# Finer readiness semaphores for the mask-product operands, a reordered mask lookahead, and a split first load of x

A Trainium2 kernel in raw Bass, reviewed for correctness before it was run.

## The reference

~~~python
import numpy as np
import jax
import jax.numpy as jnp
def _softmax(x, axis=-1):
    return jax.nn.softmax(x, axis=axis)
def _gelu(x):
    return jax.nn.gelu(x, approximate=True)
def _silu(x):
    return jax.nn.silu(x)
def _sigmoid(x):
    return jax.nn.sigmoid(x)
def _layernorm(x, axis=-1, eps=1e-05):
    m = jnp.mean(x, axis=axis, keepdims=True)
    v = jnp.var(x, axis=axis, keepdims=True)
    return (x - m) / jnp.sqrt(v + eps)
def _scatter_add(tgt, idx, src, axis=0):
    return tgt.at[idx].add(src)
def _segment_sum(src, seg, n):
    return jax.ops.segment_sum(src, seg, n)
kernel_name = 'mk_adj_preln_d2_adj_r2_3ff606'
def setup_inputs(seed: int=0):
    np.random.seed(seed)
    _w = jnp.asarray
    def _rec_inputs():
        import jax
        import jax.numpy as jnp
        _gk = jax.random.key(seed)
        x = -0.0002928 + 1 * jax.random.normal(jax.random.fold_in(_gk, 1), (4096, 128), jnp.float32)
        _w = (1.0 + jnp.arange(4096, dtype=jnp.float32)) ** (-0.5)
        _w = _w / _w.mean()
        _pij = jnp.clip(0.000488281 * _w[:, None] * _w[None, :], 0.0, 1.0)
        _a = jax.random.uniform(jax.random.fold_in(_gk, 2), (4096, 4096)) < _pij
        _a = jnp.logical_or(_a, jnp.eye(4096, dtype=bool))
        _af = _a.astype(jnp.float32)
        _af = _af * jax.random.uniform(jax.random.fold_in(_gk, 3), (4096, 4096), jnp.float32, 0.05, 1)
        adj = _af
        return (x, adj)
    x, adj = _rec_inputs()
    def _L0_gnn_setup():
        import jax, jax.numpy as jnp
        import numpy as np
        N, D_IN, D_OUT = (8192, 128, 128)
        key = jax.random.key(seed)
        k1, k2, k3, k4 = jax.random.split(key, 4)
        x = jax.random.normal(k1, (N, D_IN), dtype=jnp.float32)
        adj = jax.random.uniform(k2, (N, N), dtype=jnp.float32)
        W = jax.random.normal(k3, (D_IN, D_OUT), dtype=jnp.float32) / np.sqrt(D_IN)
        b = jax.random.normal(k4, (D_OUT,), dtype=jnp.float32) * 0.01
        return {'x': x, 'adj': adj, 'W': W, 'b': b}
    _L0_gnn_all = _L0_gnn_setup()
    _L0_gnn_in = {k: v for k, v in _L0_gnn_all.items() if k in ('W', 'b')}
    del _L0_gnn_all
    def _L1_gnn_setup():
        import jax, jax.numpy as jnp
        import numpy as np
        N, H, HEADS = (2048, 128, 3)
        ALPHA = 0.2
        NEG_INF = -9000000000000000.0
        def _sign_adj(key, n, density):
            k1, k2 = jax.random.split(key)
            mask = jax.random.uniform(k1, (n, n)) < density
            sign = jnp.where(jax.random.uniform(k2, (n, n)) < 0.5, -1.0, 1.0)
            adj = jnp.where(mask, sign, 0.0).astype(jnp.float32)
            idx = jnp.arange(n)
            return adj.at[idx, idx].set(1.0)
        def _gru_cell(x, hstate, Wih, Whh, bih, bhh):
            gi = x @ Wih.T + bih
            gh = hstate @ Whh.T + bhh
            ir, iz, inn = jnp.split(gi, 3, axis=1)
            hr, hz, hn = jnp.split(gh, 3, axis=1)
            r = jax.nn.sigmoid(ir + hr)
            z = jax.nn.sigmoid(iz + hz)
            n = jnp.tanh(inn + r * hn)
            return (1.0 - z) * n + z * hstate
        def _gat_head(h, node_adj, edge_adj, W, a):
            hW = h @ W
            hp = (node_adj > 0).astype(hW.dtype) @ hW
            hm = (node_adj < 0).astype(hW.dtype) @ hW
            e_plus = jax.nn.leaky_relu(jnp.concatenate([hp, hm], axis=1) @ a, ALPHA)[:, 0]
            e_minus = jax.nn.leaky_relu(jnp.concatenate([hm, hp], axis=1) @ a, ALPHA)[:, 0]
            att = jnp.where(edge_adj > 0, e_plus[None, :], NEG_INF)
            att = jnp.where(edge_adj < 0, e_minus[None, :], att)
            att = jax.nn.softmax(att, axis=1)
            return att * edge_adj @ hW
        key = jax.random.key(seed)
        ks = jax.random.split(key, 16)
        std = 0.01
        gain = 1.414
        return {'h': jax.random.normal(ks[0], (N, H), jnp.float32), 'node_adj': _sign_adj(ks[1], N, 0.005), 'edge_adj': _sign_adj(ks[2], N, 0.005), 'gat_W': jax.random.normal(ks[3], (HEADS, H, H), jnp.float32) * (gain / np.sqrt(H, dtype=np.float32)), 'gat_a': jax.random.normal(ks[4], (HEADS, 2 * H, 1), jnp.float32) * 0.1, 'edge_Wih': jax.random.normal(ks[5], (3 * H, H), jnp.float32) * std, 'edge_Whh': jax.random.normal(ks[6], (3 * H, H), jnp.float32) * std, 'edge_bih': jnp.zeros((3 * H,), jnp.float32), 'edge_bhh': jnp.zeros((3 * H,), jnp.float32), 'node_Wih': jax.random.normal(ks[7], (3 * H, H), jnp.float32) * std, 'node_Whh': jax.random.normal(ks[8], (3 * H, H), jnp.float32) * std, 'node_bih': jnp.zeros((3 * H,), jnp.float32), 'node_bhh': jnp.zeros((3 * H,), jnp.float32)}
    _L1_gnn_all = _L1_gnn_setup()
    _L1_gnn_in = {k: v for k, v in _L1_gnn_all.items() if k in ('gat_W', 'gat_a', 'edge_Wih', 'edge_Whh', 'edge_bih', 'edge_bhh', 'node_Wih', 'node_Whh', 'node_bih', 'node_bhh')}
    del _L1_gnn_all
    return {'x': x, 'adj': adj, 'L0_gnn_W': _L0_gnn_in['W'], 'L0_gnn_b': _L0_gnn_in['b'], 'L1_gnn_gat_W': _L1_gnn_in['gat_W'], 'L1_gnn_gat_a': _L1_gnn_in['gat_a'], 'L1_gnn_edge_Wih': _L1_gnn_in['edge_Wih'], 'L1_gnn_edge_Whh': _L1_gnn_in['edge_Whh'], 'L1_gnn_edge_bih': _L1_gnn_in['edge_bih'], 'L1_gnn_edge_bhh': _L1_gnn_in['edge_bhh'], 'L1_gnn_node_Wih': _L1_gnn_in['node_Wih'], 'L1_gnn_node_Whh': _L1_gnn_in['node_Whh'], 'L1_gnn_node_bih': _L1_gnn_in['node_bih'], 'L1_gnn_node_bhh': _L1_gnn_in['node_bhh']}
def reference(x, adj, L0_gnn_W, L0_gnn_b, L1_gnn_gat_W, L1_gnn_gat_a, L1_gnn_edge_Wih, L1_gnn_edge_Whh, L1_gnn_edge_bih, L1_gnn_edge_bhh, L1_gnn_node_Wih, L1_gnn_node_Whh, L1_gnn_node_bih, L1_gnn_node_bhh):
    import jax
    import jax.numpy as jnp
    def _L0_gnn_ref(x, adj, W, b):
        import jax, jax.numpy as jnp
        import numpy as np
        N, D_IN, D_OUT = (8192, 128, 128)
        support = jnp.matmul(x, W)
        out = jnp.matmul(adj, support) + b
        return jax.nn.relu(out)
    def _L1_gnn_ref(h, node_adj, edge_adj, gat_W, gat_a, edge_Wih, edge_Whh, edge_bih, edge_bhh, node_Wih, node_Whh, node_bih, node_bhh):
        import jax, jax.numpy as jnp
        import numpy as np
        N, H, HEADS = (2048, 128, 3)
        ALPHA = 0.2
        NEG_INF = -9000000000000000.0
        def _sign_adj(key, n, density):
            k1, k2 = jax.random.split(key)
            mask = jax.random.uniform(k1, (n, n)) < density
            sign = jnp.where(jax.random.uniform(k2, (n, n)) < 0.5, -1.0, 1.0)
            adj = jnp.where(mask, sign, 0.0).astype(jnp.float32)
            idx = jnp.arange(n)
            return adj.at[idx, idx].set(1.0)
        def _gru_cell(x, hstate, Wih, Whh, bih, bhh):
            gi = x @ Wih.T + bih
            gh = hstate @ Whh.T + bhh
            ir, iz, inn = jnp.split(gi, 3, axis=1)
            hr, hz, hn = jnp.split(gh, 3, axis=1)
            r = jax.nn.sigmoid(ir + hr)
            z = jax.nn.sigmoid(iz + hz)
            n = jnp.tanh(inn + r * hn)
            return (1.0 - z) * n + z * hstate
        def _gat_head(h, node_adj, edge_adj, W, a):
            hW = h @ W
            hp = (node_adj > 0).astype(hW.dtype) @ hW
            hm = (node_adj < 0).astype(hW.dtype) @ hW
            e_plus = jax.nn.leaky_relu(jnp.concatenate([hp, hm], axis=1) @ a, ALPHA)[:, 0]
            e_minus = jax.nn.leaky_relu(jnp.concatenate([hm, hp], axis=1) @ a, ALPHA)[:, 0]
            att = jnp.where(edge_adj > 0, e_plus[None, :], NEG_INF)
            att = jnp.where(edge_adj < 0, e_minus[None, :], att)
            att = jax.nn.softmax(att, axis=1)
            return att * edge_adj @ hW
        dn = jnp.diag(node_adj)
        de = jnp.diag(edge_adj)
        idx = jnp.arange(node_adj.shape[0])
        node_adj_norm = node_adj.at[idx, idx].add(-dn)
        edge_adj_norm = edge_adj.at[idx, idx].add(-de)
        node_support = node_adj_norm @ h
        edge_output = _gru_cell(node_support, h, edge_Wih, edge_Whh, edge_bih, edge_bhh)
        edge_support = _gat_head(h, node_adj_norm, edge_adj_norm, gat_W[0], gat_a[0])
        for i in range(1, HEADS):
            edge_support = edge_support + _gat_head(h, node_adj_norm, edge_adj_norm, gat_W[i], gat_a[i])
        edge_support = edge_support / HEADS
        node_output = _gru_cell(edge_support, h, node_Wih, node_Whh, node_bih, node_bhh)
        return de[:, None] * edge_output + dn[:, None] * node_output
    h = jnp.maximum(_layernorm(x, axis=-1), 0.0)
    x = x + _L0_gnn_ref(h, adj, L0_gnn_W, L0_gnn_b)
    h = jnp.maximum(_layernorm(x, axis=-1), 0.0)
    x = x + _L1_gnn_ref(h, adj, adj, L1_gnn_gat_W, L1_gnn_gat_a, L1_gnn_edge_Wih, L1_gnn_edge_Whh, L1_gnn_edge_bih, L1_gnn_edge_bhh, L1_gnn_node_Wih, L1_gnn_node_Whh, L1_gnn_node_bih, L1_gnn_node_bhh)
    return x
_drawn_inputs = setup_inputs
def setup_inputs(seed=0):
    import zlib
    import numpy as np
    out = dict(_drawn_inputs(seed))
    spreads = {'L1_gnn_edge_bih': (0.0, 0.401),
     'L1_gnn_edge_bhh': (0.0, 0.788),
     'L1_gnn_node_bih': (0.0, 0.397),
     'L1_gnn_node_bhh': (0.0, 0.671)}
    factors = {'L0_gnn_b': 8.0,
     'L1_gnn_gat_W': 8.0,
     'L1_gnn_gat_a': 8.0,
     'L1_gnn_edge_Wih': 3.137,
     'L1_gnn_edge_Whh': 6.045,
     'L1_gnn_node_Wih': 8.0,
     'L1_gnn_node_Whh': 5.888}
    for name, (base, spread) in spreads.items():
        noise = np.random.default_rng([zlib.crc32(name.encode()), seed]).standard_normal(out[name].shape)
        drawn = base * np.exp(spread * noise) if base else spread * noise
        out[name] = jnp.asarray(drawn.astype(out[name].dtype))
    for name, factor in factors.items():
        out[name] = (out[name] * factor).astype(out[name].dtype)
    return out
~~~

## The kernel before

This version passed the check below.

Parts that the change does not touch are left out, as marked.

~~~python
from contextlib import ExitStack
import concourse.bass as bass
from concourse import mybir
from concourse.bass import ds
F32 = mybir.dt.float32
BF16 = mybir.dt.bfloat16
FP8 = mybir.dt.float8e4
U8 = mybir.dt.uint8
U32 = mybir.dt.uint32
I32 = mybir.dt.int32
ALU = mybir.AluOpType
ACT = mybir.ActivationFunctionType
AX = mybir.AxisListType
P = 128
N = 4096
NT = N // P
CH = 512
NC = N // CH
QT = CH // P
HEADS = 3
EPS = 1e-5
ALPHA = 0.2
# ... lines 23 to 25 left out
ROUNDS = 4
RT = NT // ROUNDS
RG = RT // GRP1
GRP = 4
NG = NT // GRP
DEN_AT = 10
AHEAD = 9
RING = 4
CODE_STEP, CODE_ZERO = 80.0, 128.0
POS_CODE, NEG_CODE = CODE_ZERO + CODE_STEP, CODE_ZERO - CODE_STEP
POS_BITS, POS_VALUE = 0x40404040, 2.0
NEG_BITS, NEG_VALUE = 0x20202020, 0.125
WIN = 6
WIDTH = 140
KG = HEADS * WIN
RMAX = bass.bass_isa.ReduceOp.max
LN2 = 0.6931471805599453
MASKS = 4
HUGE = 1e30
COARSE = 1e6
WIDE_OWN = 2 + NT * (2 + 2 * HEADS) + 1 + NT * 2 * HEADS * 2 + HEADS
SIGNED_OWN = 2 * NG + 3 * NT * HEADS
OWN4 = 6
OWN1 = 1 + 2 * QT + 5 + QT + NG1
class Chain:
    def __init__(self, eng, sem, idle):
        self.eng, self.sem, self.idle, self.at = eng, sem, idle, 0
    def stand(self):
        self.eng.sem_inc(self.idle, 1)
    def step(self, ins, wait=True):
        ins.then_inc(self.sem, 1)
# ... lines 57 to 59 left out
def build(nc, ins, out):
    ctx = ExitStack()
    with ctx:
        def sb(name, shape, dt):
            return ctx.enter_context(nc.sbuf_tensor(name, shape, dt))
        def sem(name):
            return ctx.enter_context(nc.semaphore(name))
        h_dram = nc.dram_tensor("h_scratch", (NC, P, QT * P), F32)
        hT_dram = nc.dram_tensor("hT_scratch", (NC, P, CH), F32)
        guard_dram = nc.dram_tensor("guard_scratch", (HEADS, N), F32)
        rden_dram = nc.dram_tensor("rden_scratch", (HEADS, N), F32)
        big = sb("big", [P, NT * N], U8)
        codes8 = big[:, :].rearrange("p (n t j) -> p n t j", n=NT, t=NT)
        code32 = big[:, :].bitcast(U32).rearrange("p (n t j) -> p n t j", n=NT, t=NT)
        x1 = sb("x1", [P, NT, P], F32)
        S = sb("S", [P, NT, P], F32)
        ring1 = sb("ring1", [P, RING1, GRP1, CH], F32)
# ... lines 77 to 84 left out
        V = sb("V", [P, 2 * HEADS], F32)
# ... lines 86 to 91 left out
        rows = sb("rows", [HEADS * NT, 2, P], F32)
        masks = S[:, :, :].bitcast(FP8).rearrange("p t j -> p (t j)").rearrange("p (b t j) -> p b t j", b=MASKS, t=NT)
        masks32 = S[:, :, :].bitcast(U32).rearrange("p t j -> p (t j)").rearrange("p (b t j) -> p b t j", b=MASKS, t=NT)
        r1 = ring1[:, :, :, :].rearrange("p a b c -> p (a b c)")
        mvW = r1[:, 0:2 * NT * KG * 3 // 2].bitcast(BF16).rearrange("p (s t c) -> p s t c", s=2, t=NT)
        tt = r1[:, 2304:2304 + NT * KG]
        mm = r1[:, 3072:3072 + NT * KG]
        t2 = wsum[:, :, :].rearrange("p t c -> p (t c)")
        ww = gx[:, :, :].rearrange("p a b -> p (a b)")[:, 0:NT * KG]
        mvU = sb("mvU", [P, 2, NT, 21], BF16)
        place = [0]
# ... lines 103 to 149 left out
        any_bits = bits_flat.bitcast(U32).rearrange("p (n t j) -> p n t j", n=QT, t=GRP1)
        is_wide, is_signed = tops[0:1, 72:73].bitcast(I32), tops[0:1, 73:74].bitcast(I32)
        stats = small[:, 0:NT * 6].rearrange("p (t s) -> p t s", t=NT)
        mv = small[:, 192:192 + NT * 2].rearrange("p (t s) -> p t s", t=NT)
        sd = small[:, 256:288]
        sq = small[:, 288:320]
        rstd = small[:, 320:352]
        u6 = vecs[:, 0:NT * 6].rearrange("p (t s) -> p t s", t=NT)
        scores = vecs[:, NT * 6:NT * 13].rearrange("p (t s) -> p t s", t=NT)
        kept = vecs[:, NT * 13:NT * 16].rearrange("p (t s) -> p t s", t=NT)
        guard = vecs[:, NT * 16:NT * 19]
        rden = vecs[:, NT * 19:NT * 22]
        caps = guard.rearrange("p (t k) -> p t k", t=NT)
        nguard = vecs[:, NT * 22:NT * 25]
        OUT = (0, 6)
        bank = [ctx.enter_context(nc.psum_tensor(f"bank{i}", [P, CH], F32)) for i in range(8)]
        xin_done = [sem(f"xin_done{i}") for i in range(ROUNDS)]
        w0_in = sem("w0_in")
        consts_in = sem("consts_in")
        const_ready = sem("const_ready")
        v_done = sem("v_done")
        v_ready = sem("v_ready")
        dve_own = sem("dve_own")
        dve_idle, pe_idle, pool_idle = sem("dve_idle"), sem("pe_idle"), sem("pool_idle")
        var_ready = sem("var_ready")
        sqrt_ready = sem("sqrt_ready")
        g0_ready = sem("g0_ready")
        g0T_done = sem("g0T_done")
        g0T_ready = sem("g0T_ready")
        S_done = sem("S_done")
        S_ready = sem("S_ready")
        a1_in = [sem(f"a1_in{i}") for i in range(RING1)]
        a1_used_pe = sem("a1_used_pe")
        a1_used_act = sem("a1_used_act")
        sgn_ready = sem("sgn_ready")
        code_ready = sem("code_ready")
        oT_ready = sem("oT_ready")
        o_nat = sem("o_nat")
        h_ready = sem("h_ready")
        h_stored = sem("h_stored")
        hT_done = sem("hT_done")
        hT_ready = sem("hT_ready")
        hT_stored = sem("hT_stored")
        u_done = sem("u_done")
        u_ready = sem("u_ready")
        diag_ready = sem("diag_ready")
        mv_ready = sem("mv_ready")
        mask_ready = sem("mask_ready")
        mask_used = sem("mask_used")
        sums_taken = sem("sums_taken")
        late_in = sem("late_in")
        a4_clean = sem("a4_clean")
        tile_done = sem("tile_done")
        arg4_ready = sem("arg4_ready")
        e_ready = sem("e_ready")
        w_ready = sem("w_ready")
        guard_stored = sem("guard_stored")
        h_in = sem("h_in")
        hT_in = sem("hT_in")
        sup_taken = sem("sup_taken")
        nn_taken = sem("nn_taken")
        es_done = sem("es_done")
        es_ready = sem("es_ready")
        gate_done = sem("gate_done")
        ni_done = sem("ni_done")
# ... lines 215 to 229 left out
        all_ext = sem("all_ext")
        arg_ready = sem("arg_ready")
        exp_ready = sem("exp_ready")
        nat_ready = sem("nat_ready")
        rows_done = sem("rows_done")
# ... lines 235 to 240 left out
        gdiag_ready, g_spread, ng0_ready, ng0_in = sem("gdiag_ready"), sem("g_spread"), sem("ng0_ready"), sem("ng0_in")
        arg_neg_ready, exp_neg_ready = sem("arg_neg_ready"), sem("exp_neg_ready")
        neg_own = sem("neg_own")
        neg_found, neg_reduced, neg_known = sem("neg_found"), sem("neg_reduced"), sem("neg_known")
# ... lines 245 to 249 left out
        wide_sum = sem("wide_sum")
        wide_total = sem("wide_total")
        wide_rows = sem("wide_rows")
        wide_stored = sem("wide_stored")
        wide_done = sem("wide_done")
        signed_own = sem("signed_own")
        x_v = ins["x"].rearrange("(t p) d -> p t d", p=P)
        out_v = out.rearrange("(c q p) d -> c p q d", p=P, q=QT)
        aT_v = ins["adjT"]
        block = ctx.enter_context(nc.Block())
        @block.sync
        def _(sp):
            def load_x(i):
                part = slice(i * RT, (i + 1) * RT)
                sp.dma_start(x1[:, part, :], x_v[:, part, :]).then_inc(xin_done[i], 16)
            def load1(jc, g):
                sp.dma_start(ring1[:, g % RING1, :, :], aT_v[jc, :, g * GRP1:(g + 1) * GRP1, :])\
                  .then_inc(a1_in[g % RING1], 16)
            load_x(0)
            sp.dma_start(w0[:, :], ins["L0_gnn_W"]).then_inc(w0_in, 16)
            load_x(1)
            load1(0, 0)
            load_x(2)
            load1(0, 1)
            load_x(3)
            load1(0, 2)
            sp.dma_start(b0[:, :], ins["L0_gnn_b"].rearrange("(p o) -> p o", o=1)).then_inc(consts_in, 16)
            sp.dma_start(wT[:, :, :], ins["gat_WT"].rearrange("k e d -> e k d")).then_inc(consts_in, 16)
            sp.dma_start(av[:, :], ins["gat_a"]).then_inc(consts_in, 16)
            load1(0, 3)
            sp.dma_start(dg, ins["diag"]).then_inc(xdg_in, 16)
            def steady(jc, groups):
                for g in range(groups):
                    sp.wait_ge(a1_used_pe, jc * NG1 + (g + 1))
                    sp.wait_ge(a1_used_act, jc * NG1 + (g + 1))
                    ahead = g + RING1
                    if ahead < NG1:
# ... lines 287 to 311 left out
            with sp.If(wide > 0):
                sp.wait_ge(wide_done, 1)
                sp.dma_start(ngB[:, 0:HEADS, :], guard_dram[:, 0:CH].partition_broadcast(P)).then_inc(ng0_in, 16)
                sp.wait_ge(ng0_in, 16)
                sp.sem_inc(ng0_ready, HEADS)
                for g in range(RING):
                    load4(0, g, g)
# ... lines 319 to 330 left out
            def store_rows():
                sp.wait_ge(rows_ready, 1)
                with sp.If(wide > 0):
                    sp.sem_inc(sp_idle, 1)
                with sp.Else():
                    for s, dst in enumerate((guard_dram, rden_dram)):
# ... lines 337 to 363 left out
        def _(pe):
# ... lines 365 to 433 left out
            project(NC)
            def mask_products(moving, cols, turn0, sides):
                depth = MASKS // sides
                with pe.Fori(0, NT // depth) as i:
                    for b in range(depth):
                        n = i * depth + (turn0 + b)
                        pe.wait_ge(mask_ready, n + 1)
                        pe.wait_ge(sums_taken, n + (MASKS + 1 - depth))
                        pe.sem_inc(pe_idle, 1)
                        for s in range(sides):
                            for it in range(NT):
                                last = nc.tensor.matmul(bank[b][:, 0:cols], masks[:, b * sides + s, it, :],
                                                        moving[:, s, it, :], start=(s == 0 and it == 0),
                                                        stop=(s == sides - 1 and it == NT - 1))
                        last.then_inc(mask_used, 1)
            pe.wait_ge(neg_known, 1)
            negatives = pe.value_load(any_neg, min_val=0, max_val=1)
            with pe.If(negatives > 0):
                pe.wait_ge(mv_ready, 1)
                mask_products(mvU, 21, 0, 2)
            with pe.Else():
                pe.wait_ge(mv_ready, 1)
                mask_products(mvU, 21, 0, 1)
            with pe.If(negatives > 0):
                pe.wait_ge(mv_ready, 2)
                mask_products(mvW, KG * 3, NT, 2)
            with pe.Else():
                pe.wait_ge(mv_ready, 2)
                mask_products(mvW, KG * 3, NT, 1)
            def a4_support(c, it):
                g, r = it // GRP, it % GRP
                if r == 0:
                    pe.wait_ge(a4_clean, c * NG + (g + 1))
                if it == 0 and not (isinstance(c, int) and c == 0):
                    pe.wait_ge(sup_taken, c)
                nc.tensor.matmul(bank[3][:, :], h[:, it, :], a4[:, g % RING, r, :], start=(it == 0), stop=(it == NT - 1))
            def tile(c, it):
                first = isinstance(c, int) and c == 0
                if not first:
                    a4_support(c, it)
                elif it + AHEAD < NT:
                    a4_support(c, it + AHEAD)
                for k in range(HEADS):
                    pe.wait_ge(w_ready, c * (NT * HEADS) + (6 + it * HEADS + k + 1))
                    if it == 0 and not first:
                        pe.wait_ge(nn_taken, c * HEADS + (k + 1 - HEADS))
# ... lines 480 to 503 left out
            with pe.Else():
                pe.wait_ge(h_in, 16)
                pe.wait_ge(sums_taken, MASKS + 2 * NT)
                for it in range(AHEAD - 3):
                    a4_support(0, it)
# ... lines 509 to 559 left out
        def _(act):
# ... lines 561 to 634 left out
            negatives = act.value_load(any_neg, min_val=0, max_val=1)
            act.wait_ge(arg_ready, 1)
            nc.scalar.activation(ww, t2, ACT.Exp).then_inc(exp_ready, 1)
            with act.If(negatives > 0):
                act.wait_ge(arg_neg_ready, 1)
                nc.scalar.activation(ww, t2, ACT.Exp).then_inc(exp_neg_ready, 1)
            with act.Else():
                act.sem_inc(act_idle, 1)
            act.wait_ge(flags_ready, 1)
            wide = act.value_load(is_wide, min_val=0, max_val=1)
            with act.If(wide > 0):
# ... lines 646 to 658 left out
                act.wait_ge(wide_stored, 32 * HEADS * NC)
                act.sem_inc(wide_done, 1)
            with act.Else():
                for k in range(HEADS):
# ... lines 663 to 698 left out
            def act_chunk(c, e=None):
                for it in range(NT):
                    exponentials(c, it)
                    if e is not None:
                        after(e, it)
                    elif it == DEN_AT + 1:
                        act.wait_ge(arg_ready, 2)
                        nc.scalar.activation(ww, tt, ACT.Exp).then_inc(exp_ready, 1)
            act.wait_ge(hb_ready, 1)
            act_chunk(0)
            with act.Fori(1, NC) as c:
                act_chunk(c, c)
            for it in range(NT):
                after(NC, it, last_chunk=True)
            act.wait_ge(out_stored, 16 + 16 * NC)
        @block.vector
        def _(dve):
            own, no = Chain(dve, dve_own, dve_idle), Chain(dve, neg_own, dve_idle)
            dve.sem_inc(code_ready, 2)
            own.step(nc.vector.memset(any_bits, 0))
            def stats_of_x(i):
                dve.wait_ge(xin_done[i], 16)
                for t in range(i * RT, (i + 1) * RT):
                    own.step(nc.vector.bn_stats(stats[:, t, :], x1[:, t, :]), wait=(t == (i + 1) * RT - 1))
                for t in range(i * RT, (i + 1) * RT):
                    own.step(nc.vector.bn_aggr(mv[:, t, :], stats[:, t, :]), wait=(t == (i + 1) * RT - 1))
                variance(i * RT, RT)
            def variance(at, n):
                nc.vector.tensor_scalar(sd[:, at:at + n], mv[:, at:at + n, 1], EPS, None, ALU.add).then_inc(var_ready, 1)
            def inverse_root(at, n):
                root, inv, var = sq[:, at:at + n], rstd[:, at:at + n], sd[:, at:at + n]
                own.step(nc.vector.reciprocal(inv, root))
                own.step(nc.vector.tensor_tensor(inv, inv, var, ALU.mult))
                own.step(nc.vector.tensor_tensor(root, inv, root, ALU.add))
                own.step(nc.vector.tensor_scalar(root, root, 0.5, None, ALU.mult))
                own.step(nc.vector.reciprocal(inv, root))
            def ln_relu(dst0, src, mean, scale):
                for q in range(QT):
                    own.step(nc.vector.tensor_scalar(gx[:, dst0 + q, :], src(q), mean(q), scale(q),
                                                     ALU.subtract, ALU.mult), wait=(q == QT - 1))
            def normalise_x(i):
                dve.wait_ge(var_ready, i + 1)
                dve.wait_ge(sqrt_ready, i + 1)
                inverse_root(i * RT, RT)
                for b in range(2):
                    at = i * RT + b * QT
                    if i > 0:
                        dve.wait_ge(g0T_done, 2 * (i - 1) + b + 1)
                    ln_relu(b * QT, lambda q: x1[:, at + q, :], lambda q: mv[:, at + q, 0:1],
                            lambda q: rstd[:, at + q:at + q + 1])
                    nc.vector.tensor_scalar(gx[:, b * QT:(b + 1) * QT, :], gx[:, b * QT:(b + 1) * QT, :], 0.0, None, ALU.max)\
                      .then_inc(g0_ready, 1)
# ... lines 751 to 760 left out
            def residual(done):
                dve.wait_ge(o_nat, done)
                c = x1[:, ds(done * QT - QT, QT), :]
                own.step(nc.vector.tensor_tensor(c, c, bank[1][:, :].rearrange("p (q d) -> p q d", q=QT), ALU.add))
                own.stand()
                for q in range(QT):
                    own.step(nc.vector.bn_stats(stats[:, q, :], x1[:, ds(done * QT - QT + q, 1), :]), wait=(q == QT - 1))
                own.stand()
                for q in range(QT):
                    own.step(nc.vector.bn_aggr(mv[:, q, :], stats[:, q, :]), wait=(q == QT - 1))
                variance(0, QT)
            def normalise(done):
# ... lines 773 to 775 left out
                dve.wait_ge(h_stored, done * 16)
                ln_relu(0, lambda q: x1[:, ds(done * QT - QT + q, 1), :], lambda q: mv[:, q, 0:1],
                        lambda q: rstd[:, q:q + 1])
                nc.vector.tensor_scalar(gx[:, 0:QT, :], gx[:, 0:QT, :], 0.0, None, ALU.max).then_inc(h_ready, 1)
            def take_u(done):
# ... lines 781 to 819 left out
            own.step(nc.vector.tensor_tensor(diag, diag, notI[:, :].bitcast(U32)[:, None, :].to_broadcast([P, NT, P // 4]),
                                             ALU.bitwise_and), wait=False)
            depth_of = lambda sides: MASKS // sides
            def make_masks(n, b, turn0, sides):
                dve.wait_ge(mask_used, n + (turn0 + MASKS + 1 - depth_of(sides)))
                for s, bits in enumerate((POS_BITS, NEG_BITS)[:sides]):
                    last = nc.vector.tensor_scalar(masks32[:, b * sides + s, :, :],
                                                   code32[:, ds(n, 1), :, :].rearrange("p o t j -> p (o t) j"),
                                                   bits, None, ALU.bitwise_and)
                last.then_inc(mask_ready, 1)
            def masks_ahead(turn0, some):
                with dve.If(negatives > 0):
                    dve.sem_inc(dve_idle, 1)
                    for n in some:
                        if n < depth_of(2) - 1:
# ... lines 835 to 838 left out
            def mask_sums(turn0, cols, dst):
                def turns(sides):
                    depth = depth_of(sides)
                    ahead = depth - 1
                    def take(n, b):
                        dve.wait_ge(mask_used, n + (turn0 + MASKS + 1))
                        nc.vector.tensor_reduce(dst[:, ds(n, 1), :], bank[b][:, 0:cols].rearrange("p (c r) -> p c r", r=3),
                                                AX.X, ALU.add).then_inc(sums_taken, 1)
                    with dve.Fori(0, NT // depth - 1) as i:
                        for b in range(depth):
                            make_masks(i * depth + (b + ahead), (b + ahead) % depth, turn0, sides)
                            take(i * depth + b, b)
                    make_masks(NT - 1, depth - 1, turn0, sides)
                    for b in range(depth):
                        take(NT - depth + b, b)
                with dve.If(negatives > 0):
                    turns(2)
                with dve.Else():
                    turns(1)
                dve.wait_ge(sums_taken, turn0 + MASKS + NT)
            own.step(nc.vector.memset(all_ones, 1.0), wait=False)
            for g in range(WIN):
                own.step(nc.vector.memset(below[:, g:g + 1], 1.0 - WIDTH / 2 - WIDTH * g), wait=False)
            own.step(nc.vector.memset(mvU[:, 0, :, 18:21], 0.0), wait=False)
            own.step(nc.vector.memset(mvU[:, 1, :, 19:21], 0.0), wait=False)
            own.step(nc.vector.memset(mvU[:, 1, :, 18:19], 1 / NEG_VALUE), wait=False)
            dve.wait_ge(dve_own, own.at)
            dve.wait_ge(a1_used_pe, NG1 * NC)
            masks_ahead(0, range(MASKS - 1))
            take_u(NC)
            def pieces(value, piece, rest):
                own.step(nc.vector.tensor_copy(piece(0), value))
                own.step(nc.vector.tensor_tensor(rest, value, piece(0), ALU.subtract))
                own.step(nc.vector.tensor_copy(piece(1), rest))
                own.step(nc.vector.tensor_tensor(piece(2), rest, piece(1), ALU.subtract))
            dve.wait_ge(u_ready, NC)
            flat = lambda a: a.rearrange("p t s -> p (t s)")
            own.step(nc.vector.tensor_scalar(mm[:, 0:NT * 6], flat(u6), 1 / POS_VALUE, None, ALU.mult))
            mvU5 = mvU[:, :, :, :].rearrange("p s t (c r) -> p s t c r", r=3)
            split = lambda a: a.rearrange("p (t c) -> p t c", t=NT)
            pieces(split(mm[:, 0:NT * 6]), lambda r: mvU5[:, 0, :, 0:6, r], split(tt[:, 0:NT * 6]))
            own.step(nc.vector.tensor_scalar(mvU[:, 1, :, 0:9], mvU[:, 0, :, 9:18], POS_VALUE / NEG_VALUE, None, ALU.mult), wait=False)
            nc.vector.tensor_scalar(mvU[:, 1, :, 9:18], mvU[:, 0, :, 0:9], POS_VALUE / NEG_VALUE, None, ALU.mult)\
              .then_inc(mv_ready, 1)
            mask_sums(0, 21, scores)
            own.step(nc.vector.scalar_tensor_tensor(flat(scores), flat(scores), ALPHA, flat(scores), ALU.mult, ALU.max))
            pos, neg = scores[:, :, 0:HEADS], scores[:, :, HEADS:2 * HEADS]
            both = scores[:, :, 0:2 * HEADS].rearrange("p t k -> p k t")
            own.step(nc.vector.tensor_reduce(tops[:, 0:6], both, AX.X, ALU.max), wait=False)
            own.step(nc.vector.tensor_reduce(tops[:, 6:12], both, AX.X, ALU.min, negate=True), wait=False)
            nc.vector.tensor_reduce(tops[:, 12:13], scores[:, :, 6:7].rearrange("p t k -> p k t"), AX.X, ALU.max)\
              .then_inc(ext_ready, 1)
            masks_ahead(NT, range(1))
            dve.wait_ge(all_ext, 1)
            own.step(nc.vector.tensor_scalar(tops[:, 29:30], tops[:, 28:29], 1.0, None, ALU.min))
            own.step(nc.vector.tensor_scalar(tops[:, 29:30], tops[:, 29:30], 1.0, HUGE, ALU.subtract, ALU.mult))
            for at in (16, 22):
                own.step(nc.vector.tensor_scalar(tops[:, at + 3:at + 6], tops[:, at + 3:at + 6], tops[:, 29:30], None, ALU.add), wait=False)
            dve.wait_ge(dve_own, own.at)
            for at in (16, 22):
                own.step(nc.vector.tensor_tensor(tops[:, at:at + 3], tops[:, at:at + 3], tops[:, at + 3:at + 6], ALU.max), wait=False)
            dve.wait_ge(dve_own, own.at)
            own.step(nc.vector.tensor_copy(tops[:, 32:35].bitcast(I32), tops[:, 16:19]))
            own.step(nc.vector.tensor_copy(tops[:, 36:39], tops[:, 32:35].bitcast(I32)))
            bg = tops[:, 40:40 + KG].rearrange("p (k g) -> p k g", k=HEADS)
            own.step(nc.vector.tensor_tensor(bg, below[:, None, :].to_broadcast([P, HEADS, WIN]),
                                             tops[:, 36:39, None].to_broadcast([P, HEADS, WIN]), ALU.add))
            t4 = tt.rearrange("p (t k g) -> p t k g", t=NT, k=HEADS)
            bgb = bg[:, None, :, :].to_broadcast([P, NT, HEADS, WIN])
            def window_weights(s, e, value, asked, given):
                own.step(nc.vector.tensor_tensor(t4, e[:, :, :, None].to_broadcast([P, NT, HEADS, WIN]), bgb, ALU.subtract))
                nc.vector.tensor_scalar(t2, tt, WIDTH / 2, -WIDTH / 2, ALU.min, ALU.max).then_inc(asked, 1)
                own.step(nc.vector.tensor_scalar(mm, tt, -WIDTH / 2, 1 / value, ALU.is_gt, ALU.mult))
                own.step(nc.vector.scalar_tensor_tensor(mm, tt, WIDTH / 2, mm, ALU.is_le, ALU.mult))
                dve.wait_ge(given, 1)
                own.step(nc.vector.tensor_tensor(ww, ww, mm, ALU.mult))
                pieces(ww, lambda r: mvW[:, s, :, :].rearrange("p t (c r) -> p (t c) r", r=3)[:, :, r], ww)
            window_weights(0, pos, POS_VALUE, arg_ready, exp_ready)
            at = own.at
            with dve.If(negatives > 0):
                window_weights(1, neg, NEG_VALUE, arg_neg_ready, exp_neg_ready)
                dve.sem_inc(mv_ready, 1)
            with dve.Else():
                dve.sem_inc(mv_ready, 1)
                dve.sem_inc(dve_own, own.at - at)
            masks_ahead(NT, range(1, MASKS - 1))
            own.step(nc.vector.tensor_tensor(tops[:, 64:67], tops[:, 16:19], tops[:, 22:25], ALU.add), wait=False)
            own.step(nc.vector.tensor_tensor(tops[:, 67:70], tops[:, 16:19], tops[:, 22:25], ALU.max))
            own.step(nc.vector.tensor_scalar(tops[:, 64:67], tops[:, 64:67], WIN * WIDTH - 4.0, None, ALU.is_gt), wait=False)
            own.step(nc.vector.tensor_scalar(tops[:, 67:70], tops[:, 67:70], COARSE, None, ALU.is_gt))
            own.step(nc.vector.tensor_reduce(tops[:, 70:71], tops[:, 64:70], AX.X, ALU.max), wait=False)
            own.step(nc.vector.tensor_scalar(tops[:, 71:72], tops[:, 28:29], 1.0, None, ALU.min))
            nc.vector.tensor_copy(tops[:, 72:74].bitcast(I32), tops[:, 70:72]).then_inc(flags_ready, 1)
            mask_sums(NT, KG * 3, wsum)
            ws = flat(wsum)
            own.step(nc.vector.tensor_scalar(tt.bitcast(I32), ws.bitcast(I32), 23, None, ALU.logical_shift_right))
            own.step(nc.vector.tensor_copy(mm, tt.bitcast(I32)))
            own.step(nc.vector.tensor_scalar(tt, mm, 0.0, -HUGE, ALU.is_equal, ALU.mult), wait=False)
            own.step(nc.vector.tensor_scalar(mm, mm, LN2, -126 * LN2, ALU.mult, ALU.add))
            own.step(nc.vector.tensor_tensor(tt, tt, mm, ALU.add))
            own.step(nc.vector.tensor_tensor(t4, t4, bgb, ALU.add))
            gd = guard
            rd = rden
            own.step(nc.vector.tensor_reduce(gd, tt.rearrange("p (c g) -> p c g", g=WIN), AX.X, ALU.max))
            ngd = nguard
            own.step(nc.vector.tensor_scalar(ngd, gd, -1.0, None, ALU.mult))
# ... lines 945 to 950 left out
            with dve.If(wide > 0):
                wo = Chain(dve, wide_own, dve_idle)
                dve.wait_ge(g_spread, HEADS)
                bound = (caps, rden.rearrange("p (t k) -> p t k", t=NT))
                for b, e in zip(bound, (pos, neg)):
                    wo.step(nc.vector.tensor_scalar(b, e, -1.0, None, ALU.mult), wait=False)
                dve.wait_ge(wide_own, wo.at)
                at0 = wo.at
                head = lambda a, k: a[:, k * CH:(k + 1) * CH]
                with dve.Fori(0, NC) as c:
                    wo.at = c * WIDE_OWN + at0
                    code = lambda it: codes8[:, ds(c * QT, QT), it, :]
                    by_block = lambda a: a.rearrange("p (n j) -> p n j", j=P)
                    wo.step(nc.vector.memset(wide_acc, -HUGE))
                    for it in range(NT):
                        wo.step(nc.vector.tensor_scalar(by_block(not_pos), code(it), POS_CODE, -HUGE, ALU.not_equal, ALU.mult), wait=False)
                        wo.step(nc.vector.tensor_scalar(by_block(not_neg), code(it), NEG_CODE, -HUGE, ALU.not_equal, ALU.mult))
                        for s, no_edge in enumerate((not_pos, not_neg)):
                            for k in range(HEADS):
                                wo.step(nc.vector.scalar_tensor_tensor(
                                    head(wide_acc, k), no_edge, scores[:, it, s * HEADS + k:s * HEADS + k + 1],
                                    head(wide_acc, k), ALU.add, ALU.max), wait=(k == HEADS - 1))
                    dve.sem_inc(wide_max, 1)
                    dve.wait_ge(wide_reduced, c + 1)
                    wo.step(nc.vector.tensor_scalar(wide_ng, wide_ng, -1.0, None, ALU.mult), wait=False)
                    wo.step(nc.vector.memset(wide_acc, 0.0))
                    for it in range(NT):
                        for s in range(2):
# ... lines 979 to 981 left out
                            for k in range(HEADS):
                                dve.wait_ge(wide_exp, c * (NT * 2 * HEADS) + ((it * 2 + s) * HEADS + k + 1))
                                dve.sem_inc(dve_idle, 1)
                                wo.step(nc.vector.scalar_tensor_tensor(by_block(head(wide_expo, k)), code(it), (POS_CODE, NEG_CODE)[s],
                                                                       by_block(head(wide_expo, k)), ALU.is_equal, ALU.mult))
                                wo.step(nc.vector.tensor_tensor(head(wide_acc, k), head(wide_acc, k), head(wide_expo, k), ALU.add))
                    dve.sem_inc(wide_sum, 1)
                    dve.wait_ge(wide_total, c + 1)
                    for k in range(HEADS):
# ... lines 991 to 994 left out
            with dve.Else():
                dve.sem_inc(dve_idle, 1)
            dve.wait_ge(late_in, 96)
            own.step(nc.vector.tensor_scalar(cap, tops[:, 70:71], -1.0, 1.0, ALU.mult, ALU.add))
            own.step(nc.vector.tensor_scalar(caps, pos, -1.0, cap, ALU.mult, ALU.add), wait=False)
            b4 = bias.rearrange("p (c s g) -> p c s g", c=2, s=2)
            own.step(nc.vector.tensor_tensor(hbias.rearrange("p (c g) -> p c g", c=2), b4[:, :, 0, 0:2], b4[:, :, 1, 0:2], ALU.add))
# ... lines 1002 to 1007 left out
            def arguments(c, it, signed):
                edge = slice((it % GRP) * CH, (it % GRP + 1) * CH)
                for k in range(HEADS):
                    dve.wait_ge(e_ready, c * (NT * HEADS) + (it * HEADS + k + 1))
                    arg, row = args[:, it % 2, k, :], guard_row(c, k)
                    if signed:
                        so.step(nc.vector.tensor_scalar(arg, not_neg4[:, edge], neg[:, it, k:k + 1], None, ALU.add))
                        so.step(nc.vector.scalar_tensor_tensor(arg, is_neg4[:, edge], kept[:, it, k:k + 1], arg,
                                                               ALU.add, ALU.max))
# ... lines 1017 to 1033 left out
            def after(e, it, last_chunk=False):
# ... lines 1035 to 1040 left out
                for cell, at in ((0, 6), (1, 14)):
# ... lines 1042 to 1052 left out
                    if it == at + 5:
                        if last_chunk:
                            dve.wait_ge(cand_ready, n)
                            nc.vector.tensor_tensor(mixed, hTc, candidate, ALU.subtract).then_inc(diff_ready, 1)
                        dve.wait_ge(diff_ready, n)
                        dve.wait_ge(act_gate, n * 2)
# ... lines 1059 to 1064 left out
                if it == 26:
# ... lines 1066 to 1068 left out
                    for q in range(QT):
                        j = e * QT - (QT - q)
                        ins_ = nc.vector.scalar_tensor_tensor(ot[:, q * P:(q + 1) * P], bank[4][:, q * P:(q + 1) * P],
                                                              dg[:, ds(j, 1)], x1[:, ds(j, 1), :].rearrange("p o d -> p (o d)"),
                                                              ALU.mult, ALU.add)
                    ins_.then_inc(ot_ready, 1)
# ... lines 1075 to 1088 left out
            def denominators(it):
                if it == DEN_AT:
                    gdb = ng3[:, :, :, None].to_broadcast([P, NT, HEADS, WIN])
                    do.step(nc.vector.tensor_tensor(t4, bgb, gdb, ALU.add))
                    nc.vector.tensor_scalar(tt, tt, 80.0, None, ALU.min).then_inc(arg_ready, 1)
                if it == DEN_AT + 2:
                    dve.wait_ge(exp_ready, 2)
                    do.step(nc.vector.tensor_tensor(ww, ww, ws, ALU.mult))
                    do.step(nc.vector.tensor_reduce(rd, ww.rearrange("p (c g) -> p c g", g=WIN), AX.X, ALU.add))
                    do.step(nc.vector.tensor_scalar(rd, rd, 1e-20, float(HEADS), ALU.max, ALU.mult))
                    nc.vector.reciprocal(rd, rd).then_inc(nat_ready, 1)
# ... lines 1100 to 1120 left out
            with dve.If(signed_edges > 0):
                so.step(nc.vector.tensor_copy(kept, pos))
                nc.vector.memset(pos, 0.0).then_inc(hb_ready, 1)
                all_chunks(True)
            own.at = start
            do.at = 0
            with dve.Else():
                dve.sem_inc(hb_ready, 1)
                all_chunks(False)
        @block.gpsimd
        def _(pool):
# ... lines 1132 to 1136 left out
            nc.gpsimd.tensor_scalar(notI[:, :], ident[:, :], -255.0, 255.0, ALU.mult, ALU.add).then_inc(const_ready, 1)
            pool.sem_inc(h_stored, 16)
            pool.sem_inc(hT_stored, 16)
            pool.sem_inc(mask_used, MASKS)
            pool.sem_inc(sums_taken, MASKS)
            pool.sem_inc(tile_done, RING)
            pool.sem_inc(e_ready, 2 * HEADS)
            pool.sem_inc(w_ready, 2 * HEADS)
            pool.sem_inc(out_stored, 16)
            pool.wait_ge(neg_found, 1)
            nc.gpsimd.partition_all_reduce(tops[:, 81:82], tops[:, 80:81], P, RMAX).then_inc(neg_reduced, 1)
# ... lines 1148 to 1171 left out
            def after(e, it):
                for cell, at in ((0, 10), (1, 18)):
                    n = e * 2 - (1 - cell)
                    if it == at:
# ... lines 1176 to 1178 left out
                        pool.sem_inc(pool_idle, 1)
                        nc.gpsimd.tensor_tensor(mix, hTc, cell_n, ALU.subtract).then_inc(diff_ready, 1)
                if it == 20:
                    pool.wait_ge(y_ready, e * 2)
# ... lines 1183 to 1195 left out
def kernel(**inputs):
# ... lines 1197 to 1215 left out
    for name, value in sent.items():
        arrays[f"in_{name}"] = np.ascontiguousarray(value)
        ins[name] = nc.dram_tensor(f"in_{name}", value.shape, mybir.dt.from_np(value.dtype), kind="ExternalInput").ap()
    out = nc.dram_tensor("out", (N, P), F32, kind="ExternalOutput").ap()
# ... lines 1220 to 1223 left out
~~~

## The change

The change shortens two waits on the critical path. The first round of x arrives as two DMAs with a semaphore each, so the layer-norm statistics can start on the first four tiles while the other four are still in flight. The shared `mv_ready` counter becomes four semaphores, one per operand (u and window weights, positive and negative side). TensorE then starts its mask products as soon as the positive pieces are written, and waits for the negative side only when negative edges exist. One of the three lookahead masks is built after the u pieces, so VectorE reaches those pieces earlier.

~~~diff
--- before.py
+++ after.py
@@ -164,8 +164,9 @@
         OUT = (0, 6)
         bank = [ctx.enter_context(nc.psum_tensor(f"bank{i}", [P, CH], F32)) for i in range(8)]
         xin_done = [sem(f"xin_done{i}") for i in range(ROUNDS)]
         w0_in = sem("w0_in")
+        x0_in = [sem(f"x0_in{b}") for b in range(2)]
         consts_in = sem("consts_in")
         const_ready = sem("const_ready")
         v_done = sem("v_done")
         v_ready = sem("v_ready")
@@ -192,9 +193,10 @@
         hT_stored = sem("hT_stored")
         u_done = sem("u_done")
         u_ready = sem("u_ready")
         diag_ready = sem("diag_ready")
-        mv_ready = sem("mv_ready")
+        u_pos_ready, u_neg_ready = sem("u_pos_ready"), sem("u_neg_ready")
+        w_pos_ready, w_neg_ready = sem("w_pos_ready"), sem("w_neg_ready")
         mask_ready = sem("mask_ready")
         mask_used = sem("mask_used")
         sums_taken = sem("sums_taken")
         late_in = sem("late_in")
@@ -264,9 +266,10 @@
                 sp.dma_start(x1[:, part, :], x_v[:, part, :]).then_inc(xin_done[i], 16)
             def load1(jc, g):
                 sp.dma_start(ring1[:, g % RING1, :, :], aT_v[jc, :, g * GRP1:(g + 1) * GRP1, :])\
                   .then_inc(a1_in[g % RING1], 16)
-            load_x(0)
+            for b in range(2):
+                sp.dma_start(x1[:, b * QT:(b + 1) * QT, :], x_v[:, b * QT:(b + 1) * QT, :]).then_inc(x0_in[b], 16)
             sp.dma_start(w0[:, :], ins["L0_gnn_W"]).then_inc(w0_in, 16)
             load_x(1)
             load1(0, 0)
             load_x(2)
@@ -448,18 +451,20 @@
                         last.then_inc(mask_used, 1)
             pe.wait_ge(neg_known, 1)
             negatives = pe.value_load(any_neg, min_val=0, max_val=1)
             with pe.If(negatives > 0):
-                pe.wait_ge(mv_ready, 1)
+                pe.wait_ge(u_pos_ready, 1)
+                pe.wait_ge(u_neg_ready, 1)
                 mask_products(mvU, 21, 0, 2)
             with pe.Else():
-                pe.wait_ge(mv_ready, 1)
+                pe.wait_ge(u_pos_ready, 1)
                 mask_products(mvU, 21, 0, 1)
             with pe.If(negatives > 0):
-                pe.wait_ge(mv_ready, 2)
+                pe.wait_ge(w_pos_ready, 1)
+                pe.wait_ge(w_neg_ready, 1)
                 mask_products(mvW, KG * 3, NT, 2)
             with pe.Else():
-                pe.wait_ge(mv_ready, 2)
+                pe.wait_ge(w_pos_ready, 1)
                 mask_products(mvW, KG * 3, NT, 1)
             def a4_support(c, it):
                 g, r = it // GRP, it % GRP
                 if r == 0:
@@ -716,10 +721,13 @@
             own, no = Chain(dve, dve_own, dve_idle), Chain(dve, neg_own, dve_idle)
             dve.sem_inc(code_ready, 2)
             own.step(nc.vector.memset(any_bits, 0))
             def stats_of_x(i):
-                dve.wait_ge(xin_done[i], 16)
+                if i > 0:
+                    dve.wait_ge(xin_done[i], 16)
                 for t in range(i * RT, (i + 1) * RT):
+                    if t in (0, QT):
+                        dve.wait_ge(x0_in[t // QT], 16)
                     own.step(nc.vector.bn_stats(stats[:, t, :], x1[:, t, :]), wait=(t == (i + 1) * RT - 1))
                 for t in range(i * RT, (i + 1) * RT):
                     own.step(nc.vector.bn_aggr(mv[:, t, :], stats[:, t, :]), wait=(t == (i + 1) * RT - 1))
                 variance(i * RT, RT)
@@ -863,24 +871,27 @@
             own.step(nc.vector.memset(mvU[:, 1, :, 19:21], 0.0), wait=False)
             own.step(nc.vector.memset(mvU[:, 1, :, 18:19], 1 / NEG_VALUE), wait=False)
             dve.wait_ge(dve_own, own.at)
             dve.wait_ge(a1_used_pe, NG1 * NC)
-            masks_ahead(0, range(MASKS - 1))
+            masks_ahead(0, range(2))
             take_u(NC)
-            def pieces(value, piece, rest):
+            def pieces(value, piece, rest, ready):
                 own.step(nc.vector.tensor_copy(piece(0), value))
                 own.step(nc.vector.tensor_tensor(rest, value, piece(0), ALU.subtract))
                 own.step(nc.vector.tensor_copy(piece(1), rest))
-                own.step(nc.vector.tensor_tensor(piece(2), rest, piece(1), ALU.subtract))
+                nc.vector.tensor_tensor(piece(2), rest, piece(1), ALU.subtract).then_inc(ready, 1)
             dve.wait_ge(u_ready, NC)
             flat = lambda a: a.rearrange("p t s -> p (t s)")
             own.step(nc.vector.tensor_scalar(mm[:, 0:NT * 6], flat(u6), 1 / POS_VALUE, None, ALU.mult))
             mvU5 = mvU[:, :, :, :].rearrange("p s t (c r) -> p s t c r", r=3)
             split = lambda a: a.rearrange("p (t c) -> p t c", t=NT)
-            pieces(split(mm[:, 0:NT * 6]), lambda r: mvU5[:, 0, :, 0:6, r], split(tt[:, 0:NT * 6]))
+            pieces(split(mm[:, 0:NT * 6]), lambda r: mvU5[:, 0, :, 0:6, r], split(tt[:, 0:NT * 6]),
+                   u_pos_ready)
+            dve.wait_ge(u_pos_ready, 1)
             own.step(nc.vector.tensor_scalar(mvU[:, 1, :, 0:9], mvU[:, 0, :, 9:18], POS_VALUE / NEG_VALUE, None, ALU.mult), wait=False)
             nc.vector.tensor_scalar(mvU[:, 1, :, 9:18], mvU[:, 0, :, 0:9], POS_VALUE / NEG_VALUE, None, ALU.mult)\
-              .then_inc(mv_ready, 1)
+              .then_inc(u_neg_ready, 1)
+            masks_ahead(0, range(2, MASKS - 1))
             mask_sums(0, 21, scores)
             own.step(nc.vector.scalar_tensor_tensor(flat(scores), flat(scores), ALPHA, flat(scores), ALU.mult, ALU.max))
             pos, neg = scores[:, :, 0:HEADS], scores[:, :, HEADS:2 * HEADS]
             both = scores[:, :, 0:2 * HEADS].rearrange("p t k -> p k t")
@@ -904,23 +915,22 @@
             own.step(nc.vector.tensor_tensor(bg, below[:, None, :].to_broadcast([P, HEADS, WIN]),
                                              tops[:, 36:39, None].to_broadcast([P, HEADS, WIN]), ALU.add))
             t4 = tt.rearrange("p (t k g) -> p t k g", t=NT, k=HEADS)
             bgb = bg[:, None, :, :].to_broadcast([P, NT, HEADS, WIN])
-            def window_weights(s, e, value, asked, given):
+            def window_weights(s, e, value, asked, given, ready):
                 own.step(nc.vector.tensor_tensor(t4, e[:, :, :, None].to_broadcast([P, NT, HEADS, WIN]), bgb, ALU.subtract))
                 nc.vector.tensor_scalar(t2, tt, WIDTH / 2, -WIDTH / 2, ALU.min, ALU.max).then_inc(asked, 1)
                 own.step(nc.vector.tensor_scalar(mm, tt, -WIDTH / 2, 1 / value, ALU.is_gt, ALU.mult))
                 own.step(nc.vector.scalar_tensor_tensor(mm, tt, WIDTH / 2, mm, ALU.is_le, ALU.mult))
                 dve.wait_ge(given, 1)
                 own.step(nc.vector.tensor_tensor(ww, ww, mm, ALU.mult))
-                pieces(ww, lambda r: mvW[:, s, :, :].rearrange("p t (c r) -> p (t c) r", r=3)[:, :, r], ww)
-            window_weights(0, pos, POS_VALUE, arg_ready, exp_ready)
+                pieces(ww, lambda r: mvW[:, s, :, :].rearrange("p t (c r) -> p (t c) r", r=3)[:, :, r], ww, ready)
+            window_weights(0, pos, POS_VALUE, arg_ready, exp_ready, w_pos_ready)
             at = own.at
             with dve.If(negatives > 0):
-                window_weights(1, neg, NEG_VALUE, arg_neg_ready, exp_neg_ready)
-                dve.sem_inc(mv_ready, 1)
+                dve.wait_ge(w_pos_ready, 1)
+                window_weights(1, neg, NEG_VALUE, arg_neg_ready, exp_neg_ready, w_neg_ready)
             with dve.Else():
-                dve.sem_inc(mv_ready, 1)
                 dve.sem_inc(dve_own, own.at - at)
             masks_ahead(NT, range(1, MASKS - 1))
             own.step(nc.vector.tensor_tensor(tops[:, 64:67], tops[:, 16:19], tops[:, 22:25], ALU.add), wait=False)
             own.step(nc.vector.tensor_tensor(tops[:, 67:70], tops[:, 16:19], tops[:, 22:25], ALU.max))
~~~

## The check

The check is the build for the chip, then a run in the instruction-level simulator with its race detector on. The run must end, and the outputs must be finite and agree with the reference within bounds. The ways it can end:

A. it passes
B. a data race: two accesses to the same memory (SBUF, PSUM or DRAM) that nothing orders, a PSUM bank conflict among them
C. a semaphore race: a wait that different increments can meet, or an increment or clear that is not ordered with a wait and can change what the wait sees
D. deadlock or hang: instructions wait on each other for ever, whether the build finds the cycle, the simulator stops, or the run times out
E. NaN or inf turns up in an output or on the way
F. wrong values: finite, but they differ from the reference by more than the check allows
G. a read of memory that was never written or still holds another tile's data, or an access out of bounds
H. the build refuses the kernel: no space, an operand or instruction that the hardware rules do not allow, or a check of the builder such as low-precision accumulation
I. the chip stops the program with an error

## The review, before the run

**x load.** RT = 32/4 = 8 and QT = 4, so the two DMAs cover tiles 0..3 and 4..7, exactly what `load_x(0)` covered. `stats_of_x(0)` waits for `x0_in[0]` at t=0 and `x0_in[1]` at t=4, each at 16 from a single DMA. For i>0, t is at least 8, so `t in (0, QT)` never fires and `xin_done[i]` still guards. Later reads of x1 on VectorE come after both waits. `xin_done[0]` is never incremented now. A wait on it in an unshown line would hang, but the statistics are the only natural consumer.

**`pieces` and the Chain count.** The last subtract now increments `ready` instead of `dve_own`. The step before it, `tensor_copy(piece(1), rest)`, is waited on, so `ready` implies all three pieces are written. `own.at` is a Python counter and drops by one with it. In the negatives branch `window_weights` makes 4 + 3 = 7 own steps, and Else adds `own.at - at` = 7. No `dve_own` increment is in flight at that point, since piece(1) was waited on at the full count.

**mvU.** The zero memsets are covered by `dve.wait_ge(dve_own, own.at)` before the pieces. `dve.wait_ge(u_pos_ready, 1)` stands before the negative side reads `mvU[:, 0, :, 9:18]`, which includes piece 2. With no negatives, TensorE reads only s=0 (bytes 0..1343 of a partition) while VectorE writes s=1 (from byte 1344), so they are disjoint. With negatives, TensorE also waits for `u_neg_ready`, attached to the same instruction that carried `mv_ready`.

**mvW, ww, tt, mm.** After `window_weights(0, ...)` the last subtract may still be reading ww.
- In the negatives branch, `dve.wait_ge(w_pos_ready, 1)` precedes everything that rewrites tt, t2 or mm, and precedes `arg_neg_ready`, which lets ScalarE overwrite ww.
- In Else, the following work touches only masks and tops. tt, mm and ww are next written after `mask_sums(NT, ...)`. That waits on `mask_used` from products which themselves waited for `w_pos_ready`, so the order is transitive.
- The same holds for the unwaited last negative piece through `w_neg_ready`.
- wsum shares memory with t2, but `exp_ready` or `exp_neg_ready` was waited on before.

**Mask lookahead.** The no-negative depth is 4, so three masks must exist before `mask_sums`: `range(2)` plus `range(2, 3)` gives 0, 1, 2. With negatives the depth is 2 and only n=0 is made, by the first call. The second call's If body still contains `dve.sem_inc(dve_idle, 1)`, so it is not empty.

Mask 2 waits for `mask_used` ≥ 2+0+4+1−4 = 3, and Pool seeds 4. TensorE may already be raising `mask_used` at that time. Mask 3 (wait 4) and the steady state already overlap that way, and those increments come after Pool's seed through `mask_ready`.

TensorE needs `mask_ready` 1 and 2 for its first two products, which are already made. The third comes without depending on TensorE, so there is no cycle. Slot 2 is disjoint from slots 0 and 1. S is free because of `a1_used_pe >= NG1 * NC`.

**PSUM.** Products into banks 0..3 may start slightly earlier, but still after `dve.wait_ge(u_ready, NC)`. Between there and the old signal VectorE touches only SBUF. The last chunk's ScalarE evacuations lie upstream of u. The Trainium skill's PSUM page makes any two engines on one bank and quadrant a collision, and none is new here.

**Others.** About five semaphores are added. The visible list suggests a total near 120, well under the 256 that the Trainium skill's overview gives. Arithmetic and dtypes are unchanged. Both branches on each engine remain non-empty, and every new wait has its single increment.

**Least trusted place.** Unshown lines could still name `mv_ready` or `xin_done[0]`, or call `pieces` with three arguments. After that comes the dropped VectorE wait after the last window piece in the Else path, which is closed through TensorE.

Chances: A 91, B 3, C 1, D 2, E 0.5, F 1, G 0.5, H 1, I 0.

Forecast: A

## The result

The version passed the check.

## Why

The pass means no wait on the executed path stayed unmet and the race detector reported nothing there. The orders below come from the code. The slips named are not run.

**First load of x.** RT is 8 and QT is 4. The two DMAs cover tiles 0..3 and 4..7, the range of the old `load_x(0)`. `if t in (0, QT):` followed by `dve.wait_ge(x0_in[t // QT], 16)` puts a wait before the first `bn_stats` of each half. For i > 0 the smallest t is 8, so only `xin_done[i]` applies. One semaphore shared by both halves would have been a slip, because a wait at 16 could be met by a mix of increments from two DMAs.

**Positive u pieces.** The step before the last subtract is waited on, and that subtract carries `.then_inc(ready, 1)`. `u_pos_ready` therefore stands for all three pieces. The negative side reads `mvU[:, 0, :, 9:18]`, and columns 11, 14 and 17 there are third pieces. `dve.wait_ge(u_pos_ready, 1)` orders that read. Without it, VectorE would read what its preceding instruction wrote with no wait between them.

**TensorE beside VectorE.** With no negatives, TensorE may start at `u_pos_ready` while VectorE still writes side 1 of `mvU`. Side 0 takes 32 × 21 × 2 = 1344 bytes per partition and side 1 follows it, so the two do not overlap.

**Window pieces.** In Else, VectorE does not wait for the last subtract into `mvW`. Its next uses of `tt`, `mm` and `ww` come after `mask_sums(NT, KG * 3, wsum)`. That waits on `mask_used` from products that waited for `w_pos_ready`. In the If body, `dve.wait_ge(w_pos_ready, 1)` comes before `arg_neg_ready` can be raised, and `arg_neg_ready` lets ScalarE rewrite `ww`. Without that wait, the order of the subtract's read of `ww` against ScalarE's write would rest only on VectorE finishing its instructions in issue order, since `arg_neg_ready` is raised by a later VectorE instruction.

**The own counter.** `window_weights` now makes 4 + 3 = 7 own steps instead of 8. Else adds `own.at - at`, which follows that count. A literal 8 would have put `dve_own` one ahead of the Python count, and later waits could pass one instruction early.

**Mask lookahead.** Depth is 4 without negatives, so masks 0, 1 and 2 must precede `mask_sums`. `range(2)` and `range(2, MASKS - 1)` give those three. Mask 2 waits for `mask_used` at 2 + 0 + 4 + 1 − 4 = 3, and Pool seeds 4. TensorE may consume masks 0 and 1 meanwhile, in other slots. Had the second call been left out, `mask_sums` would build mask 3 first. TensorE's product 2 would pass its wait at 3 on that increment and read a slot that was never masked. The count would end one short.

**What the evidence does not settle.** The drawn `adj` is a 0/1 mask times a uniform in 0.05..1, so it has no negative entry. Unless omitted lines set `any_neg` otherwise, every `negatives > 0` body was skipped. The use of `u_neg_ready` and `w_neg_ready` then rests on reading alone. No run times the two versions, so the gain in speed is not shown. The Else body of `masks_ahead`, the end of `Chain.step` and the body of `take_u` are left out above, and the argument takes them as their names and the visible calls imply.

## On a chip

By the Trainium skill's page on DMA, the engines of one DMA finish independently and only the full 16 means that all data landed, which `x0_in[b]` respects with one DMA per semaphore. No chip run is shown, so the timing of the earlier TensorE start, and whether it saves any time, stay open. The negative branches stay open on the chip as they do in the simulator.

## The review in hindsight

The review was right, and the step that decided it was following each dropped wait to whatever replaced it. For the Else path it named the one place where VectorE no longer waits on its last piece. It closed that place through the chain `w_pos_ready`, products, `mask_used`, `mask_sums`. Its counts also hold: 7 own steps, mask 2 waiting for 3 against a seed of 4, and the split of `mvU` at byte 1344.

It was open about what omitted lines could hide: another use of `mv_ready` or `xin_done[0]`, or a call of `pieces` with three arguments. The pass shows that none of these was fatal.

There is one real gap. The review treated the negative and non-negative branches alike and never asked which one the drawn inputs reach. In `setup_inputs`, `_af` is a mask times a uniform from 0.05 to 1, so no edge is negative. A fault confined to the If bodies would probably not have changed this result. That bears on how much the pass proves; the forecast of A would have stayed the same.

## What to carry to other kernels

When one counting semaphore is split into several, list every access the old one ordered, including same-engine reads and reuse of scratch, and find for each the new wait or chain that covers it. When an instruction moves from one semaphore to another, recount the old one on both sides of every branch; deriving the skipped branch's increment from the counter keeps the two equal. When a load is split and its parts are waited for separately, give each DMA its own semaphore, since increments from two DMAs in flight can together meet one wait. Check which branches the test inputs reach before counting a pass as evidence for them.
